# A change to a kernel

A Trainium2 kernel in Tile for eight cores. Each change is traced through the code before it is run; then its result is given, and at the end why.

## The inputs

From the reference program:

~~~python
kernel_name = 'mk_prb_d1_jaxref_r4_d80e76'
~~~

The reference program's inputs, by name, type and shape, before any split over the cores:

~~~text
L0_attn_x: bfloat16 [8, 1024, 256]
L0_attn_Wq: bfloat16 [256, 512]
L0_attn_Wk: bfloat16 [256, 512]
L0_attn_Wv: bfloat16 [256, 256]
L0_attn_Wo: bfloat16 [256, 256]
L0_attn_lambda_q1: bfloat16 [16]
L0_attn_lambda_k1: bfloat16 [16]
L0_attn_lambda_q2: bfloat16 [16]
L0_attn_lambda_k2: bfloat16 [16]
L0_attn_gamma: bfloat16 [256]
L0_attn_beta: bfloat16 [256]
L0_ffn_q_node_w: bfloat16 [15, 256]
L0_ffn_q_node_b: bfloat16 [15]
L0_ffn_q_w1: bfloat16 [16, 256, 64]
L0_ffn_q_b1: bfloat16 [16, 64]
L0_ffn_q_w2: bfloat16 [16, 64, 256]
L0_ffn_q_b2: bfloat16 [16, 256]
L0_ffn_k_node_w: bfloat16 [15, 256]
L0_ffn_k_node_b: bfloat16 [15]
L0_ffn_k_w1: bfloat16 [16, 256, 64]
L0_ffn_k_b1: bfloat16 [16, 64]
L0_ffn_k_w2: bfloat16 [16, 64, 256]
L0_ffn_k_b2: bfloat16 [16, 256]
L0_ffn_v_node_w: bfloat16 [15, 256]
L0_ffn_v_node_b: bfloat16 [15]
L0_ffn_v_w1: bfloat16 [16, 256, 64]
L0_ffn_v_b1: bfloat16 [16, 64]
L0_ffn_v_w2: bfloat16 [16, 64, 256]
L0_ffn_v_b2: bfloat16 [16, 256]
~~~

## The kernel

This version passes the check below.

~~~python
import math
import concourse.bass as bass
from concourse import mybir
from concourse.masks import make_identity
_SH = (("core_a", "core_b", "hbm"), None, None)
def input_shard_spec():
    return {"L0_attn_x": _SH}
BF = mybir.dt.bfloat16
F32 = mybir.dt.float32
OP = mybir.AluOpType
AF = mybir.ActivationFunctionType
AX = mybir.AxisListType
P = 128
BIG = float(2.0**100)
LAMBDA_INIT = 0.8 - 0.6 * math.exp(-0.3 * 11)
ATTN_SCALE = 0.25
SAFE = 68.0
CYCLE_PE_NS = 1390.0
def kernel(tc, ins, outs):
    nc = tc.nc
    from contextlib import ExitStack
    with ExitStack() as ctx:
        _body(ctx, tc, nc, ins, outs[0])
def _body(ctx, tc, nc, ins, out):
    V, S, G, T = nc.vector, nc.scalar, nc.gpsimd, nc.tensor
    const = ctx.enter_context(tc.sbuf_pool(name="const", bufs=1))
    hp = ctx.enter_context(tc.sbuf_pool(name="hid", bufs=1))
    wk = ctx.enter_context(tc.sbuf_pool(name="work", bufs=2))
    pp = ctx.enter_context(tc.sbuf_pool(name="probs", bufs=10))
    psS = ctx.enter_context(tc.psum_pool(name="psS", bufs=3))
    psF = ctx.enter_context(tc.psum_pool(name="psF", bufs=2))
    def A(k):
        t = ins["L0_" + k]
        return t[tuple(slice(None) for _ in t.shape)]
    xr = const.tile([P, 8, 256], BF, name="xr")
    xv = A("attn_x")[0].rearrange("(p t) d -> p t d", t=8)
    wq = hp.tile([P, 2, 512], BF, name="wq", offset=40960)
    wkk = hp.tile([P, 2, 512], BF, name="wkk", offset=43008)
    nc.sync.dma_start(out=xr[:, 0:4, :], in_=xv[:, 0:4, :])
    nc.scalar.dma_start(out=xr[:, 4:8, :], in_=xv[:, 4:8, :])
    nc.sync.dma_start(out=wq[:], in_=A("attn_Wq").rearrange("(ko p) m -> p ko m", p=P))
    nc.scalar.dma_start(out=wkk[:], in_=A("attn_Wk").rearrange("(ko p) m -> p ko m", p=P))
    ident = const.tile([P, P], BF, name="ident")
    make_identity(nc, ident[:])
    wv = const.tile([P, 2, 256], BF, name="wv")
    wo = const.tile([P, 2, 256], BF, name="wo")
    nc.sync.dma_start(out=wv[:], in_=A("attn_Wv").rearrange("(ko p) m -> p ko m", p=P))
    nodes = const.tile([45, 256], BF, name="nodes")
    nbB = const.tile([P, 45], BF, name="nbB")
    lamv = const.tile([P, 4, 16], BF, name="lamv")
    for f, p in enumerate("kvq"):
        nc.sync.dma_start(out=nodes[15 * f : 15 * f + 15, :], in_=A(f"ffn_{p}_node_w"))
        nc.sync.dma_start(out=nbB[:, 15 * f : 15 * f + 15], in_=A(f"ffn_{p}_node_b").partition_broadcast(P))
    for n, k in enumerate(("lambda_q1", "lambda_k1", "lambda_q2", "lambda_k2")):
        nc.sync.dma_start(out=lamv[:, n, :], in_=A("attn_" + k).partition_broadcast(P))
    w1, w2, b2x, lx = {}, {}, {}, {}
    for f, p in enumerate("kvq"):
        w1[f] = const.tile([P, 2, 16, 64], BF, name=f"w1{p}")
        b2x[f] = const.tile([96, 256], BF, name=f"b2x{p}")
        lx[f] = const.tile([96, 1024], BF, name=f"lx{p}")
        for ko in range(2):
            nc.sync.dma_start(
                out=w1[f][:, ko, :, :],
                in_=A(f"ffn_{p}_w1")[:, ko * P : (ko + 1) * P, :].rearrange("l p h -> p l h"),
            )
        if f == 1:
            w2[f] = const.tile([P, 8, 256], BF, name=f"w2{p}")
            nc.sync.dma_start(
                out=w2[f][:], in_=A(f"ffn_{p}_w2").rearrange("l h d -> (l h) d").rearrange("(m p) d -> p m d", p=P)
            )
    gam = const.tile([P, 256], BF, name="gam")
    bet = const.tile([P, 256], BF, name="bet")
    nc.sync.dma_start(out=wo[:], in_=A("attn_Wo").rearrange("(ko p) m -> p ko m", p=P))
    nc.sync.dma_start(out=gam[:], in_=A("attn_gamma").partition_broadcast(P))
    nc.sync.dma_start(out=bet[:], in_=A("attn_beta").partition_broadcast(P))
    ones = const.tile([P, P], BF, name="ones")
    G.memset(ones[:], 1.0)
    mhalf = const.tile([P, 8], F32, name="mhalf")
    G.memset(mhalf[:], -0.5)
    I32 = mybir.dt.int32
    evn = const.tile([P, 2], F32, name="evn")
    id4 = ident[:].rearrange("p (j c) -> p j c", c=32)
    for s in range(2):
        V.tensor_reduce(out=evn[:, s : s + 1], in_=id4[:, :, 16 * s : 16 * s + 16], axis=AX.XY, op=OP.add)
    def rsqrt(out_, var, n, tag):
        v = wk.tile([P, n], F32, name=f"rv{tag}")
        V.tensor_scalar(out=v[:], in0=var, scalar1=1e-5, scalar2=None, op0=OP.add)
        G.tensor_tensor(out=out_, in0=v[:], in1=mhalf[:, 0:n], op=OP.pow)
        return v
    st = const.tile([P, 8, 6], F32, name="st")
    mv = const.tile([P, 8, 2], F32, name="mv")
    rstd = const.tile([P, 8], F32, name="rstd")
    zz = const.tile([P, 3, 8], F32, name="zz")
    std, negm = zz[:, 0, :], zz[:, 1, :]
    nmr = const.tile([P, 8], F32, name="nmr")
    xn = hp.tile([P, 8, 256], BF, name="xn", offset=32768)
    xT = const.tile([P, 2, 1024], BF, name="xT")
    xnT = const.tile([P, 2, 1024], BF, name="xnT")
    epsv = {}
    def ln_stats(h, ts_):
        for t in ts_:
            V.bn_stats(out=st[:, t, :], in_=xr[:, t, :])
        for t in range(4 * h, 4 * h + 4):
            V.bn_aggr(out=mv[:, t, :], in_=st[:, t, :])
        t4 = slice(4 * h, 4 * h + 4)
        epsv[h] = rsqrt(rstd[:, t4], mv[:, t4, 1], 4, "a")
    def ln_apply(h):
        t4 = slice(4 * h, 4 * h + 4)
        if h == 0:
            V.scalar_tensor_tensor(out=nmr[:, t4], in0=mv[:, t4, 0], scalar=-1.0, in1=rstd[:, t4], op0=OP.mult, op1=OP.mult)
        for t in range(4 * h, 4 * h + 4):
            if t % 2 == 0 and h == 0:
                S.activation(out=xn[:, t, :], in_=xr[:, t, :], func=AF.Identity, scale=rstd[:, t : t + 1], bias=nmr[:, t : t + 1])
            else:
                V.tensor_scalar(
                    out=xn[:, t, :], in0=xr[:, t, :], scalar1=mv[:, t, 0:1], scalar2=rstd[:, t : t + 1],
                    op0=OP.subtract, op1=OP.mult,
                )
    def ln_std(h):
        t4 = slice(4 * h, 4 * h + 4)
        V.tensor_tensor(out=std[:, t4], in0=epsv[h][:], in1=rstd[:, t4], op=OP.mult)
    def warm(n):
        ps = psF.tile([P, 512], F32, name="F")
        for _ in range(n):
            T.matmul(ps[:], ident[:], xr[:, 0:2, :].rearrange("p a b -> p (a b)"), start=True, stop=True)
    def tr_half(src, dst, h):
        ps = psF.tile([P, 2, 512], BF, name="F")
        for t in range(4):
            for ko in range(2):
                T.transpose(ps[:, ko, t * P : (t + 1) * P], src[:, 4 * h + t, ko * P : (ko + 1) * P], ident[:])
        V.tensor_copy(out=dst[:, :, h * 512 : (h + 1) * 512], in_=ps[:])
    QT = [const.tile([P, 4, 1024], BF, name=f"QT{s}") for s in range(2)]
    KT = const.tile([P, 4, 1024], BF, name="KT")
    Vx = const.tile([P, 8, 16, 17], BF, name="Vx")
    qm = const.tile([P, 4, 2], F32, name="qm")
    km = const.tile([P, 4], F32, name="km")
    def proj_mm(w, i, h):
        ps = psF.tile([P, 512], F32, name="F")
        for ko in range(2):
            T.matmul(ps[:], w[:, ko, i * P : (i + 1) * P], xnT[:, ko, h * 512 : (h + 1) * 512], start=ko == 0, stop=ko == 1)
        return ps
    def proj_k(i, h, eng=None):
        ps = proj_mm(wkk, i, h)
        dst = KT[:, i, h * 512 : (h + 1) * 512]
        if eng is S:
            S.activation(out=dst, in_=ps[:], func=AF.Copy)
        else:
            V.tensor_copy(out=dst, in_=ps[:])
    def proj_q0(h):
        ps = proj_mm(wq, 0, h)
        sl = slice(h * 512, (h + 1) * 512)
        V.tensor_scalar(out=QT[0][:, 0, sl], in0=ps[:], scalar1=evn[:, 0:1], scalar2=None, op0=OP.mult)
        if h == 0:
            ln_apply(1)
        V.tensor_scalar(out=QT[1][:, 0, sl], in0=ps[:], scalar1=evn[:, 1:2], scalar2=None, op0=OP.mult)
    def proj_q(i, h):
        ps = proj_mm(wq, i, h)
        sl = slice(h * 512, (h + 1) * 512)
        qu = wk.tile([P, 512], BF, name="qu")
        V.tensor_copy(out=qu[:], in_=ps[:])
        for s in range(2):
            G.tensor_scalar(out=QT[s][:, i, sl], in0=qu[:], scalar1=evn[:, s : s + 1], scalar2=1.0, op0=OP.mult, op1=OP.mult)
    bad = const.tile([P, 1], F32, name="bad")
    badi = const.tile([P, 1], I32, name="badi")
    attn_fb = const.tile([P, 8, 256], BF, name="attn_fb")
    grp = const.tile([P, 8], F32, name="grp")
    def score_bound():
        V.tensor_reduce(out=grp[:], in_=ident[:].rearrange("p (g c) -> p g c", c=16), axis=AX.X, op=OP.add)
        for i in range(4):
            for s in range(2):
                V.tensor_reduce(out=qm[:, i, s : s + 1], in_=QT[s][:, i, :], axis=AX.X, op=OP.max, apply_absolute_value=True)
                yield 50
        for i in range(4):
            V.tensor_reduce(out=km[:, i : i + 1], in_=KT[:, i, :], axis=AX.X, op=OP.max, apply_absolute_value=True)
            yield 50
        qx = wk.tile([P, 4], F32, name="qx", bufs=1)
        V.tensor_tensor(out=qx[:], in0=qm[:, :, 0], in1=qm[:, :, 1], op=OP.max)
        V.tensor_tensor(out=qx[:], in0=qx[:], in1=km[:], op=OP.mult)
        px = wk.tile([P, 4, 8], BF, name="px", bufs=1)
        V.tensor_tensor(
            out=px[:], in0=qx[:].unsqueeze(2).to_broadcast([P, 4, 8]), in1=grp[:].unsqueeze(1).to_broadcast([P, 4, 8]), op=OP.mult
        )
        yield 200
        ps = psF.tile([P, 512], F32, name="F")
        T.matmul(ps[:, 0:32], ones[:], px[:].rearrange("p a b -> p (a b)"), start=True, stop=True)
        V.tensor_reduce(out=bad[:], in_=ps[:, 0:32], axis=AX.X, op=OP.max)
        V.tensor_scalar(out=bad[:], in0=bad[:], scalar1=SAFE / ATTN_SCALE, scalar2=None, op0=OP.is_gt)
        V.tensor_copy(out=badi[:], in_=bad[:])
        yield 50
    bound = score_bound()
    def fallback():
        flag = nc.values_load(badi[0:1, 0:1], min_val=0, max_val=1)
        with tc.If(flag > 0):
            with tc.For_i(0, 8, hint_engines=()) as t, tc.For_i(0, 4, hint_engines=()) as i, tc.For_i(0, 4, hint_engines=()) as j:
                for s in range(2):
                    qh = wk.tile([P, P], BF, name="qh")
                    V.tensor_tensor(
                        out=qh[:], in0=QT[s][:, bass.ds(i, 1), bass.ds(t * P, P)].rearrange("p a b -> p (a b)"),
                        in1=grp[:, bass.ds(j * 2 + s, 1)].to_broadcast([P, P]), op=OP.mult,
                    )
                    m2 = wk.tile([P, 2], F32, name="fm2")
                    s2 = wk.tile([P, 2], F32, name="fs2")
                    nm = wk.tile([P, 1], F32, name="nm")
                    pf = wk.tile([P, 1024], BF, name="pf")
                    ssum = wk.tile([P, 1], F32, name="ssum")
                    for done in range(2):
                        for h in range(2):
                            sl = slice(h * 512, (h + 1) * 512)
                            ps = psF.tile([P, 512], F32, name="F")
                            T.matmul(ps[:], qh[:], KT[:, bass.ds(i, 1), sl].rearrange("p a b -> p (a b)"), start=True, stop=True)
                            if not done:
                                V.tensor_reduce(out=m2[:, h : h + 1], in_=ps[:], axis=AX.X, op=OP.max)
                            else:
                                S.activation(out=pf[:, sl], in_=ps[:], func=AF.Exp, bias=nm[:], scale=ATTN_SCALE, accum_out=s2[:, h : h + 1])
                        if not done:
                            V.tensor_tensor(out=nm[:], in0=m2[:, 0:1], in1=m2[:, 1:2], op=OP.max)
                            V.tensor_scalar(out=nm[:], in0=nm[:], scalar1=-ATTN_SCALE, scalar2=None, op0=OP.mult)
                    V.tensor_tensor(out=ssum[:], in0=s2[:, 0:1], in1=s2[:, 1:2], op=OP.add)
                    V.reciprocal(out=ssum[:], in_=ssum[:])
                    if s == 1:
                        V.tensor_tensor(out=ssum[:], in0=ssum[:], in1=lam[:], op=OP.mult)
                    pt = psF.tile([P, 8, P], BF, name="F")
                    for kt in range(8):
                        T.transpose(pt[:, kt, :], pf[:, kt * P : (kt + 1) * P], ident[:])
                    ptS = wk.tile([P, 8, P], BF, name="ptS")
                    V.tensor_copy(out=ptS[:], in_=pt[:])
                    po = psF.tile([P, 512], F32, name="F")
                    for kt in range(8):
                        T.matmul(
                            po[:, 0:16], ptS[:, kt, :], Vx[:, kt, bass.ds(i * 4 + j, 1), 0:16].rearrange("p a b -> p (a b)"),
                            start=kt == 0, stop=kt == 7,
                        )
                    of = wk.tile([P, 16], F32, name=f"of{s}")
                    V.tensor_scalar(out=of[:], in0=po[:, 0:16], scalar1=ssum[:], scalar2=None, op0=OP.mult)
                    if s == 0:
                        of0 = of
                V.tensor_tensor(
                    out=attn_fb[:, bass.ds(t, 1), bass.ds(i * 64 + j * 16, 16)],
                    in0=of0[:].unsqueeze(1), in1=of[:].unsqueeze(1), op=OP.subtract,
                )
    def guard(t0, n, c0, c1):
        V.copy_predicated(
            out=attn[:, t0 : t0 + n, c0:c1], mask=badi[:].unsqueeze(2).to_broadcast([P, n, c1 - c0]), data=attn_fb[:, t0 : t0 + n, c0:c1]
        )
    lam = const.tile([P, 1], F32, name="lam")
    ones3 = const.tile([P, 3, 96], BF, name="ones3")
    RB = const.tile([96, P], BF, name="RB")
    def small_consts():
        id3 = ident[0:96, 0:96].rearrange("p (f c) -> p f c", c=32)
        rbm = wk.tile([96, 1], F32, name="rbm", bufs=1)
        V.tensor_reduce(out=rbm[:], in_=id3[:, 0, 18:25:3], axis=AX.X, op=OP.add)
        V.tensor_scalar(out=RB[:], in0=ones[0:96, :], scalar1=rbm[:], scalar2=None, op0=OP.mult)
        lp = wk.tile([P, 2, 16], F32, name="lp", bufs=1)
        ls = wk.tile([P, 2], F32, name="ls", bufs=1)
        le = wk.tile([P, 2], F32, name="le", bufs=1)
        lv = lamv[:].rearrange("p (a b) d -> p a b d", b=2)
        V.tensor_tensor(out=lp[:], in0=lv[:, :, 0, :], in1=lv[:, :, 1, :], op=OP.mult)
        V.tensor_reduce(out=ls[:], in_=lp[:], axis=AX.X, op=OP.add)
        S.activation(out=le[:], in_=ls[:], func=AF.Exp)
        V.tensor_tensor(out=lam[:], in0=le[:, 0:1], in1=le[:, 1:2], op=OP.subtract)
        V.tensor_scalar(out=lam[:], in0=lam[:], scalar1=LAMBDA_INIT, scalar2=None, op0=OP.add)
    def proj_v(kt2):
        ps = psF.tile([P, 2, 256], F32, name="F")
        for a in range(2):
            kt = 2 * kt2 + a
            for ko in range(2):
                T.matmul(ps[:, a, :], xnT[:, ko, kt * P : (kt + 1) * P], wv[:, ko, :], start=(a == 0 and ko == 0), stop=ko == 1, skip_group_check=True)
        V.tensor_copy(
            out=Vx[:, 2 * kt2 : 2 * kt2 + 2, :, 0:16], in_=ps[:].rearrange("p a (h d) -> p a h d", d=16)
        )
        yield 550
    nwT = const.tile([P, 2, 45], BF, name="nwT")
    cN = const.tile([P, 45], F32, name="cN")
    E = hp.tile([P, 24, 32], BF, name="E", offset=16384)
    E2 = hp.tile([P, 24, 32], BF, name="E2", offset=18432)
    ET = const.tile([96, 1024], BF, name="ET")
    E2T = const.tile([96, 1024], BF, name="E2T")
    rb = const.tile([P, 1024], F32, name="rb")
    pz = const.tile([P, 3, 3, 8], BF, name="pz")
    tf = const.tile([P, 3, 8], F32, name="tf")
    def prep_ffn():
        V.tensor_scalar(out=negm, in0=mv[:, :, 0], scalar1=-1.0, scalar2=None, op0=OP.mult)
        V.tensor_copy(out=zz[:, 2, :], in_=rstd[:])
        V.tensor_copy(out=pz[:, 0], in_=zz[:])
        V.tensor_tensor(out=tf[:], in0=zz[:], in1=pz[:, 0], op=OP.subtract)
        V.tensor_copy(out=pz[:, 1], in_=tf[:])
        V.tensor_tensor(out=tf[:], in0=tf[:], in1=pz[:, 1], op=OP.subtract)
        V.tensor_copy(out=pz[:, 2], in_=tf[:])
        ps = psF.tile([P, 2, 512], BF, name="F")
        for ko in range(2):
            T.transpose(ps[:, ko, 0:45], nodes[:, ko * P : (ko + 1) * P], ident[0:45, 0:45])
        V.tensor_copy(out=nwT[:], in_=ps[:, :, 0:45])
        yield 200, 1
        ps = psF.tile([P, 512], F32, name="F")
        for t in range(8):
            for ko in range(2):
                T.matmul(ps[:, t * 45 : (t + 1) * 45], xT[:, ko, t * P : (t + 1) * P], nwT[:, ko, :], start=(t == 0 and ko == 0), stop=ko == 1, skip_group_check=True)
        for ko in range(2):
            T.matmul(ps[:, 400:445], ones[:], nwT[:, ko, :], start=False, stop=ko == 1, skip_group_check=True)
        V.tensor_copy(out=cN[:], in_=ps[:, 400:445])
        raw = hp.tile([P, 8, 45], F32, name="raw", offset=20480)
        V.tensor_copy(out=raw[:], in_=ps[:, 0:360].rearrange("p (t n) -> p t n", n=45))
        yield 800, 1
        s1 = hp.tile([P, 8, 45], F32, name="s1", offset=0)
        s2 = hp.tile([P, 8, 45], F32, name="s2", offset=2048)
        b8 = lambda a: a.unsqueeze(1).to_broadcast([P, 8, 45])
        b45 = lambda a: a.unsqueeze(2).to_broadcast([P, 8, 45])
        V.tensor_tensor(out=s1[:], in0=b8(nbB[:]), in1=b45(std), op=OP.mult)
        V.tensor_tensor(out=s2[:], in0=b8(cN[:]), in1=b45(negm), op=OP.mult)
        V.tensor_tensor(out=s1[:], in0=s1[:], in1=s2[:], op=OP.add)
        V.tensor_tensor(out=s2[:], in0=raw[:], in1=s1[:], op=OP.add)
        bits = hp.tile([P, 24, 15], F32, name="bits", offset=4096)
        V.tensor_scalar(
            out=bits[:], in0=s2[:].rearrange("p t (f n) -> p (t f) n", n=15), scalar1=0.0, scalar2=None, op0=OP.is_ge
        )
        yield 100, 1
        prev = None
        for lv_ in range(4):
            if lv_ == 3:
                yield 100, 1
            n = 1 << lv_
            cur = hp.tile([P, 24, n, 2], F32, name=f"pl{lv_}", offset=6144 + 2048 * lv_)
            bl = bits[:, :, n - 1 : 2 * n - 1]
            if prev is None:
                V.tensor_copy(out=cur[:, :, :, 1], in_=bl)
                V.tensor_scalar(out=cur[:, :, :, 0], in0=bl, scalar1=-1.0, scalar2=1.0, op0=OP.mult, op1=OP.add)
            else:
                pv = prev[:].rearrange("p g a b -> p g (a b)")
                V.tensor_tensor(out=cur[:, :, :, 1], in0=pv, in1=bl, op=OP.mult)
                V.tensor_tensor(out=cur[:, :, :, 0], in0=pv, in1=cur[:, :, :, 1], op=OP.subtract)
            prev = cur
        sel = prev[:].rearrange("p g a b -> p g (a b)")
        yield 100, 1
        V.tensor_scalar(out=E[:, :, 0:16], in0=sel, scalar1=-1.0, scalar2=None, op0=OP.add)
        E4 = E[:].rearrange("p (t f) c -> p t f c", f=3)
        V.tensor_copy(
            out=E4[:, :, :, 16:25], in_=pz[:].rearrange("p k v t -> p t (k v)").unsqueeze(2).to_broadcast([P, 8, 3, 9])
        )
        V.tensor_copy(out=E4[:, :, :, 25], in_=pz[:, 0, 1, :].unsqueeze(2).to_broadcast([P, 8, 3]))
        sel4 = sel.rearrange("p (t f) l -> p t f l", f=3)
        E24 = E2[:].rearrange("p (t f) c -> p t f c", f=3)
        for r in range(2):
            G.tensor_tensor(
                out=E24[:, :, :, 16 * r : 16 * r + 16], in0=sel4,
                in1=pz[:, r, 0, :].unsqueeze(2).unsqueeze(3).to_broadcast([P, 8, 3, 16]), op=OP.mult,
            )
        yield 100, 2
        for src, dst in ((E, ET), (E2, E2T)):
            ps = psF.tile([P, 1024], BF, name="F")
            for t in range(8):
                T.transpose(ps[0:96, t * P : (t + 1) * P], src[:, 3 * t : 3 * t + 3, :].rearrange("p f c -> p (f c)"), ident[:])
            V.tensor_copy(out=dst[:], in_=ps[0:96, :])
            yield 550, 1
        for h in range(2):
            ps = psF.tile([P, 512], F32, name="F")
            T.matmul(ps[:], RB[:], ET[:, h * 512 : (h + 1) * 512], start=True, stop=True)
            V.tensor_copy(out=rb[:, h * 512 : (h + 1) * 512], in_=ps[:])
            yield 300
    span = [False]
    chs = hp.tile([96, 1024], BF, name="chs", offset=36864)
    cls_ = hp.tile([96, 1024], BF, name="cls", offset=38912)
    def prep_lx():
        for f, p in enumerate("kvq"):
            for r in range(2):
                nc.sync.dma_start(
                    out=lx[f][32 * f + 16 + 3 * r : 32 * f + 17 + 3 * r, :],
                    in_=A(f"ffn_{p}_b1").rearrange("l h -> (l h)").unsqueeze(0),
                )
            G.tensor_scalar(
                out=lx[f][32 * f : 32 * f + 16, :].rearrange("p (l c) -> p l c", c=64),
                in0=ident[32 * f : 32 * f + 16, 32 * f : 32 * f + 16].unsqueeze(2).to_broadcast([16, 16, 64]),
                scalar1=BIG, scalar2=1.0, op0=OP.mult, op1=OP.mult,
            )
        for h in range(2):
            ps = psF.tile([P, 512], F32, name="F")
            sl = slice(h * 512, (h + 1) * 512)
            for f in range(3):
                for ko in range(2):
                    T.matmul(
                        ps[0:96, :], ones3[:, f, :], w1[f][:, ko, 8 * h : 8 * h + 8, :].rearrange("p l h -> p (l h)"),
                        start=f == 0 and ko == 0, stop=f == 2 and ko == 1,
                    )
                if f == 1:
                    span[0] = True
                    yield 1150, 1
            V.tensor_copy(out=chs[:, sl], in_=ps[0:96, :])
            V.tensor_tensor(out=cls_[:, sl], in0=ps[0:96, :], in1=chs[:, sl], op=OP.subtract)
            span[0] = False
            yield 600, 1
        for f in range(3):
            for row, src in ((17, chs), (20, chs), (25, cls_)):
                nc.sync.dma_start(out=lx[f][32 * f + row : 32 * f + row + 1, :], in_=src[32 * f : 32 * f + 1, :])
        yield 50
    FR = mybir.dt.float32r
    hid, hv = [], []
    def alloc_hidden(f):
        if f == 1:
            hv.extend(hp.tile([P, 1024], BF, name=f"hv{m}", offset=2048 * m) for m in range(8))
        else:
            hid[:] = [hp.tile([P, 1024], FR, name=f"hid{f}{m}", offset=4096 * m) for m in range(8)]
    w2f = {}
    def w2_wide(f):
        w2f[f] = const.tile([P, 8, 256], FR, name="w2f")
        G.dma_start(
            out=w2f[f][:], in_=A("ffn_%s_w2" % "kvq"[f]).rearrange("l h d -> (l h) d").rearrange("(m p) d -> p m d", p=P)
        )
    def ffn_hidden(f):
        alloc_hidden(f)
        for m in range(8):
            if f == 2 and m == 3:
                w2_wide(2)
            for h in range(2):
                sl = slice(h * 512, (h + 1) * 512)
                ps = psF.tile([P, 512], F32, name="F")
                for ko in range(2):
                    T.matmul(
                        ps[:], w1[f][:, ko, 2 * m : 2 * m + 2, :].rearrange("p l h -> p (l h)"), xT[:, ko, sl],
                        start=ko == 0, stop=False,
                    )
                T.matmul(ps[:], lx[f][:, m * P : (m + 1) * P], ET[:, sl], start=False, stop=True)
                dst = hv[m] if f == 1 else hid[m]
                V.tensor_scalar(out=dst[:, sl], in0=ps[:], scalar1=0.0, scalar2=None, op0=OP.max)
                yield 820
    qkf = {f: [const.tile([P, 1024], FR, name=f"qk{f}{d}") for d in range(2)] for f in (0, 2)}
    def ffn_out_t(f):
        for d in range(2):
            for h in range(2):
                sl = slice(h * 512, (h + 1) * 512)
                ps = psF.tile([P, 512], F32, name="F")
                span[0] = True
                T.matmul(ps[:], b2x[f][:, d * P : (d + 1) * P], E2T[:, sl], start=True, stop=False)
                for m in range(8):
                    T.matmul(ps[:], w2f[f][:, m, d * P : (d + 1) * P], hid[m][:, sl], start=False, stop=m == 7)
                    if m in (1, 4):
                        yield 800
                if f == 0:
                    V.scalar_tensor_tensor(out=qkf[f][d][:, sl], in0=ps[:], scalar=1.0 / 16.0, in1=rb[:, sl], op0=OP.mult, op1=OP.mult)
                else:
                    V.tensor_copy(out=qkf[f][d][:, sl], in_=ps[:])
                span[0] = False
                yield 800
    vvb = []
    def ffn_out_v(f):
        vvb.append(hp.tile([P, 8, 256], BF, name="vv", offset=40960))
        vv = vvb[0]
        for kt in range(8):
            ps = psF.tile([P, 512], F32, name="F")
            ts_ = slice(kt * P, (kt + 1) * P)
            T.matmul(ps[:, 0:256], E2T[:, ts_], b2x[f][:], start=True, stop=False)
            for m in range(8):
                T.matmul(ps[:, 0:256], hv[m][:, ts_], w2[f][:, m, :], start=False, stop=m == 7)
            V.tensor_scalar(out=vv[:, kt, :], in0=ps[:, 0:256], scalar1=rstd[:, kt : kt + 1], scalar2=None, op0=OP.mult)
            yield 1050
    xb = const.tile([P, 8, 256], F32, name="xb")
    fa = {}
    def fa_scores(t, h):
        ts_ = slice(t * P, (t + 1) * P)
        sl = slice(h * 512, (h + 1) * 512)
        if h == 0:
            fa[t] = {"sc": hp.tile([P, 1024], F32, name=f"sc{t}", offset=16384 + 4096 * (t % 2)), "mx": wk.tile([P, 2], F32, name="mx")}
        ps = psF.tile([P, 512], F32, name="F")
        for d in range(2):
            T.matmul(ps[:], qkf[2][d][:, ts_], qkf[0][d][:, sl], start=d == 0, stop=d == 1)
        V.tensor_scalar(
            out=fa[t]["sc"][:, sl], in0=ps[:], scalar1=1.0, scalar2=None, op0=OP.mult, op1=OP.max, accum_out=fa[t]["mx"][:, h : h + 1]
        )
        if h == 1:
            nm = wk.tile([P, 1], F32, name="nm")
            V.tensor_tensor(out=nm[:], in0=fa[t]["mx"][:, 0:1], in1=fa[t]["mx"][:, 1:2], op=OP.max)
            V.scalar_tensor_tensor(out=nm[:], in0=nm[:], scalar=-1.0, in1=rstd[:, t : t + 1], op0=OP.mult, op1=OP.mult)
            pf = fa[t]["pf"] = wk.tile([P, 1024], BF, name="pf")
            ssum = fa[t]["ssum"] = wk.tile([P, 1], F32, name="fsum", bufs=4)
            S.activation(out=pf[:], in_=fa[t]["sc"][:], func=AF.Exp, bias=nm[:], scale=rstd[:, t : t + 1], accum_out=ssum[:])
        yield 560
    def fa_pt(t):
        pt = psF.tile([P, 8, P], BF, name="F")
        for kt in range(8):
            T.transpose(pt[:, kt, :], fa[t]["pf"][:, kt * P : (kt + 1) * P], ident[:])
        fa[t]["ptS"] = wk.tile([P, 8, P], BF, name="ptS")
        V.tensor_copy(out=fa[t]["ptS"][:], in_=pt[:])
        V.reciprocal(out=fa[t]["ssum"][:], in_=fa[t]["ssum"][:])
        return 550
    def fa_pv(t):
        po = psF.tile([P, 512], F32, name="F")
        for kt in range(8):
            T.matmul(po[:, 0:256], fa[t]["ptS"][:, kt, :], vvb[0][:, kt, :], start=kt == 0, stop=kt == 7)
        V.scalar_tensor_tensor(out=xb[:, t, :], in0=po[:, 0:256], scalar=fa[t]["ssum"][:], in1=xb[:, t, :], op0=OP.mult, op1=OP.add)
        ffn_done[0] = t + 1
        return 1080
    attn = hp.tile([P, 8, 256], BF, name="attn", offset=32768)
    keep = {}
    def qk(u, k0):
        q0, w, i, s = u
        g = 512 // w
        tiles = []
        pss = [psS.tile([P, 2, 512], F32, name="S") for _ in range(2)]
        for a in range(g):
            kt = k0 + a
            for j in range(4):
                r = slice(32 * j, 32 * j + 32)
                T.matmul(
                    pss[j // 2][:, j % 2, a * w : (a + 1) * w], KT[r, i, kt * P : (kt + 1) * P], QT[s][r, i, q0 : q0 + w],
                    start=True, stop=True,
                )
        for jp in range(2):
            pt = pp.tile([P, 2, 512], BF, name="P")
            S.activation(out=pt[:], in_=pss[jp][:], func=AF.Exp, scale=ATTN_SCALE)
            tiles.append(pt)
        return tiles
    def av_piece(u, k0, tiles, first, last):
        q0, w, i, s = u
        nq = w // P
        g = 512 // w
        if first:
            keep["ps"] = psF.tile([P, nq, 4, 17], F32, name="F")
        ps = keep["ps"]
        for a in range(g):
            for j in range(4):
                for qt in range(nq):
                    T.matmul(
                        ps[:, qt, j, :], tiles[j // 2][:, j % 2, a * w + qt * P : a * w + (qt + 1) * P], Vx[:, k0 + a, 4 * i + j, :],
                        start=first and a == 0 and j == 0 and qt == 0, stop=last and a == g - 1, skip_group_check=True,
                    )
        if not last:
            return
        ktend = k0 + g
        src = ps[:]
        if w == 512:
            if ktend == 4:
                keep["part"] = wk.tile([P, 4, 4, 17], F32, name="part")
                V.tensor_copy(out=keep["part"][:], in_=ps[:])
                return
            tot = wk.tile([P, 4, 4, 17], F32, name="tot", bufs=1)
            V.tensor_tensor(out=tot[:], in0=ps[:], in1=keep["part"][:], op=OP.add)
            src = tot[:]
        r = wk.tile([P, nq, 4], F32, name="rcp")
        V.reciprocal(out=r[:], in_=src[:, :, :, 16])
        if s == 1:
            V.tensor_scalar(out=r[:], in0=r[:], scalar1=lam[:], scalar2=None, op0=OP.mult)
        o = wk.tile([P, nq, 4, 16], F32, name=f"o{s}")
        V.tensor_tensor(out=o[:], in0=src[:, :, :, 0:16], in1=r[:].unsqueeze(3).to_broadcast([P, nq, 4, 16]), op=OP.mult)
        if s == 0:
            keep["o0"] = o
        else:
            t0 = q0 // P
            V.tensor_tensor(
                out=attn[:, t0 : t0 + nq, 64 * i : 64 * i + 64].rearrange("p t (h d) -> p t h d", d=16),
                in0=keep["o0"][:], in1=o[:], op=OP.subtract,
            )
            if q0 > 0:
                guard(t0, nq, 64 * i, 64 * i + 64)
    yt = {}
    def final(q0, w):
        t0, n = q0 // P, w // P
        y = yt[q0] = hp.tile([P, n, 256], BF, name=f"y{q0}", offset=36864 + 2 * 256 * t0)
        if q0 == 0:
            guard(0, n, 0, 256)
            yield 50, 1
        aT = wk.tile([P, 2, n, P], BF, name="aT", bufs=1)
        ps = psF.tile([P, 2, n, P], BF, name="F")
        for q in range(n):
            for ko in range(2):
                T.transpose(ps[:, ko, q, :], attn[:, t0 + q, ko * P : (ko + 1) * P], ident[:])
        V.tensor_copy(out=aT[:], in_=ps[:])
        yield 130 * n, 1
        prev = None
        def close(a, yn, l2):
            V.scalar_tensor_tensor(out=y[:, a, :], in0=yn[:], scalar=l2[:], in1=xb[:, t0 + a, :], op0=OP.mult, op1=OP.add)
        for a in range(n):
            ps = psF.tile([P, 256], F32, name="F")
            for ko in range(2):
                T.matmul(ps[:], aT[:, ko, a, :], wo[:, ko, :], start=ko == 0, stop=ko == 1)
            s2 = wk.tile([P, 6], F32, name="st2")
            m2 = wk.tile([P, 2], F32, name="mv2")
            yn = wk.tile([P, 256], F32, name="yn")
            l2 = wk.tile([P, 1], F32, name="l2")
            V.bn_stats(out=s2[:], in_=ps[:])
            V.bn_aggr(out=m2[:], in_=s2[:])
            rsqrt(l2[:], m2[:, 1:2], 1, "b")
            V.scalar_tensor_tensor(out=yn[:], in0=ps[:], scalar=m2[:, 0:1], in1=gam[:], op0=OP.subtract, op1=OP.mult)
            if prev:
                close(*prev)
            prev = (a, yn, l2)
            yield 240, 1
        close(*prev)
        yield 50, 1
    def send(q0, w):
        t0, n = q0 // P, w // P
        ev = hp.tile([P, 8, n * 256], BF, name=f"ev{q0}", offset=2048 * (t0 * 2 if t0 == 0 else {4: 0, 6: 4, 7: 6}[t0]))
        with tc.collective(replica_groups=[list(range(8))], shared_outs=[ev[:]], sems=1) as cc:
            (recv,) = cc.sems
            cc.remote_dma_broadcast_einops(
                ev[:], yt[q0][:].rearrange("p t d -> p (t d)"), remote_sem=recv, repeat="R p f -> S p R f"
            )
            cc.wait_inc(recv, 16, acquire=[ev[:]])
        ov = out[:, :, :].rearrange("r (p t) d -> p r t d", t=8)[:, :, t0 : t0 + n, :]
        last = t0 + n == 8
        for r in range(0, 8, 4):
            for t in range(n):
                eng = nc.scalar if last and r else nc.sync
                eng.dma_start(
                    out=ov[:, r : r + 4, t, :], in_=ev[:, r : r + 4, t * 256 : (t + 1) * 256]
                )
    def run(g):
        for _ in g:
            pass
    def pool_init():
        G.memset(Vx[:, :, :, 16:17], 1.0)
        G.memset(E[:], 0.0)
        G.memset(ones3[:], 0.0)
        for f in range(3):
            G.memset(ones3[:, f, 32 * f : 32 * f + 32], 1.0)
        for f, p in enumerate("kvq"):
            G.memset(lx[f][:], 0.0)
            G.memset(b2x[f][:], 0.0)
            for r in range(2):
                nc.sync.dma_start(out=b2x[f][32 * f + 16 * r : 32 * f + 16 * r + 16, :], in_=A(f"ffn_{p}_b2"))
        G.memset(attn_fb[:], 0.0)
    with tc.manual_schedule(engines={mybir.EngineType.PE, mybir.EngineType.DVE, mybir.EngineType.Pool}):
        ln_stats(0, [0, 1, 2, 3])
        V.bn_stats(out=st[:, 4, :], in_=xr[:, 4, :])
        V.bn_stats(out=st[:, 5, :], in_=xr[:, 5, :])
        ln_apply(0)
        warm(10)
        tr_half(xn, xnT, 0)
        ln_stats(1, [6, 7])
        warm(3)
        proj_k(0, 0, S)
        proj_q0(0)
        pool_init()
        chunks = [(0, 512), (512, 256), (768, 128), (896, 128)]
        ffn_done = [0]
        def background():
            tr_half(xn, xnT, 1)
            yield 550
            yield from proj_v(0)
            proj_k(0, 1)
            yield 600
            for k in range(1, 4):
                yield from proj_v(k)
            small_consts()
            for h in range(2):
                ln_std(h)
            yield 100, 1
            for h in range(2):
                tr_half(xr, xT, h)
                yield 550, 1
            for t in range(8):
                G.tensor_tensor(out=xb[:, t, :], in0=xr[:, t, :], in1=bet[:], op=OP.add)
            yield from prep_ffn()
            w2_wide(0)
            while not lx_ready:
                yield 0, 1
            yield from ffn_hidden(0)
            yield from ffn_out_t(0)
            yield from ffn_hidden(2)
            yield from ffn_out_t(2)
            yield from ffn_hidden(1)
            yield from ffn_out_v(1)
            for t in range(10):
                if t < 8:
                    yield from fa_scores(t, 0)
                if t >= 2:
                    yield fa_pv(t - 2)
                if t < 8:
                    yield from fa_scores(t, 1)
                if 1 <= t <= 8:
                    yield fa_pt(t - 1), int(t > 6)
        due = [0]
        lx_ready = []
        def projections():
            for due[0], key, i, h in (
                (14, 1, 1, 0), (14, 0, 1, 0), (18, 1, 1, 1), (30, None, 0, 0), (30, 1, 2, 0), (30, 0, 2, 0), (34, 1, 2, 1), (43, 1, 3, 0),
                (44, 0, 3, 0), (46, 1, 3, 1), (47, 0, 0, 1), (48, 0, 1, 1), (50, 0, 2, 1), (51, 0, 3, 1),
            ):
                if key is None:
                    yield from prep_lx()
                    lx_ready.append(True)
                elif key:
                    proj_k(i, h)
                elif i == 0:
                    proj_q0(h)
                else:
                    proj_q(i, h)
                yield 600, 1
            due[0] = 52
            for _ in bound:
                yield 50, 1
            yield 0, 1
            checked.append(True)
        def finish(ch):
            yield from final(*ch)
            send(*ch)
        work = []
        for q0, w in chunks:
            for i in range(4):
                for s in range(2):
                    for k0 in range(0, 8, 512 // w):
                        work.append(((q0, w, i, s), k0))
        streams = {"main": [background(), 1], "proj": [projections(), 7]}
        credit = 0.0
        spent = [0.0]
        bursts = []
        group = []
        after = []
        checked = []
        def pick(c):
            order = ["final", "main", "proj"]
            if due[0] - 3 <= c:
                order = ["final", "proj", "main"]
            for name in order:
                if name in streams and streams[name][1] <= c:
                    return name
            return None
        def step(c):
            if checked and not span[0]:
                checked.clear()
                fallback()
                return 0
            name = pick(c)
            if name is None:
                return None
            d = next(streams[name][0], None)
            if d is None:
                del streams[name]
                return 0
            if isinstance(d, tuple):
                streams[name][1] = c + d[1]
                d = d[0]
            spent[0] += d
            return d
        marks = []
        for c, (u, k0) in enumerate(work):
            q0, w, i, s = u
            tiles = qk(u, k0)
            credit += CYCLE_PE_NS
            burst = bursts[0] if bursts and bursts[0][0] <= c else None
            if burst:
                bursts.pop(0)
                for n, (uu, kk, tt) in enumerate(burst[1]):
                    av_piece(uu, kk, tt, n == 0, n == len(burst[1]) - 1)
                    credit -= 420
                uu, kk, _ = burst[1][-1]
                if uu[2] == 3 and uu[3] == 1 and kk + 512 // uu[1] == 8:
                    after.append((uu[0], uu[1], c + 1))
            if credit > 0 and not (burst and len(burst[1]) > 2):
                if after and after[0][2] <= c and after[0][0] + after[0][1] <= ffn_done[0] * P:
                    if "final" not in streams:
                        streams["final"] = [finish(after.pop(0)[:2]), c]
                while credit > 0:
                    d = step(c)
                    if d is None:
                        credit = min(credit, 700.0)
                        break
                    credit -= d
            marks.append((c, int(spent[0]), ffn_done[0]))
            group.append((u, k0, tiles))
            g = 512 // w
            if k0 + g == 8 or (w == 512 and k0 == 3):
                bursts.append((c + 2, group))
                group = []
        print("bg marks", marks[::8], "total", spent[0], "left", {k: sum(1 for _ in v[0]) for k, v in streams.items()})
        for _, group in bursts:
            for n, (uu, kk, tt) in enumerate(group):
                av_piece(uu, kk, tt, n == 0, n == len(group) - 1)
        after.append(chunks[-1])
        for ch in after:
            run(finish(ch[:2]))
~~~

## The check

Each version is built for the chip and then run in the instruction-level simulator with its race detector on. The run must end, and the outputs must be finite and agree with the reference within bounds. A version can fail by a data race, a semaphore race, a deadlock, NaN or inf, wrong values, a read of memory that it has not written, or a refusal by the build. The simulator fills memory that was never written with NaN and refuses most reads of bytes that still belong to an earlier tile. Tile gives a tile its slot at its first write; tiles of one tag take their slots in the order in which the code first writes them, while other ready work may be reordered; a deadlock over slots is found when the kernel is built.

## Change 1, to the kernel above

~~~diff
--- before.py
+++ after.py
@@ -96,20 +96,23 @@
     xn = hp.tile([P, 8, 256], BF, name="xn", offset=32768)
     xT = const.tile([P, 2, 1024], BF, name="xT")
     xnT = const.tile([P, 2, 1024], BF, name="xnT")
-    epsv = {}
-    def ln_stats(h, ts_):
-        for t in ts_:
-            V.bn_stats(out=st[:, t, :], in_=xr[:, t, :])
-        for t in range(4 * h, 4 * h + 4):
-            V.bn_aggr(out=mv[:, t, :], in_=st[:, t, :])
-        t4 = slice(4 * h, 4 * h + 4)
-        epsv[h] = rsqrt(rstd[:, t4], mv[:, t4, 1], 4, "a")
+    epsv = const.tile([P, 8], F32, name="epsv")
+    def ln_stats(h, pairs):
+        for p0, raw in pairs:
+            if raw:
+                for t in (p0, p0 + 1):
+                    V.bn_stats(out=st[:, t, :], in_=xr[:, t, :])
+            for t in (p0, p0 + 1):
+                V.bn_aggr(out=mv[:, t, :], in_=st[:, t, :])
+            t2 = slice(p0, p0 + 2)
+            V.tensor_scalar(out=epsv[:, t2], in0=mv[:, t2, 1], scalar1=1e-5, scalar2=None, op0=OP.add)
+            G.tensor_tensor(out=rstd[:, t2], in0=epsv[:, t2], in1=mhalf[:, 0:2], op=OP.pow)
     def ln_apply(h):
         t4 = slice(4 * h, 4 * h + 4)
-        if h == 0:
-            V.scalar_tensor_tensor(out=nmr[:, t4], in0=mv[:, t4, 0], scalar=-1.0, in1=rstd[:, t4], op0=OP.mult, op1=OP.mult)
         for t in range(4 * h, 4 * h + 4):
             if t % 2 == 0 and h == 0:
+                t2 = slice(t, t + 2)
+                V.scalar_tensor_tensor(out=nmr[:, t2], in0=mv[:, t2, 0], scalar=-1.0, in1=rstd[:, t2], op0=OP.mult, op1=OP.mult)
                 S.activation(out=xn[:, t, :], in_=xr[:, t, :], func=AF.Identity, scale=rstd[:, t : t + 1], bias=nmr[:, t : t + 1])
             else:
                 V.tensor_scalar(
@@ -118,7 +121,7 @@
                 )
     def ln_std(h):
         t4 = slice(4 * h, 4 * h + 4)
-        V.tensor_tensor(out=std[:, t4], in0=epsv[h][:], in1=rstd[:, t4], op=OP.mult)
+        V.tensor_tensor(out=std[:, t4], in0=epsv[:, t4], in1=rstd[:, t4], op=OP.mult)
     def warm(n):
         ps = psF.tile([P, 512], F32, name="F")
         for _ in range(n):
@@ -484,9 +487,11 @@
         po = psF.tile([P, 512], F32, name="F")
         for kt in range(8):
             T.matmul(po[:, 0:256], fa[t]["ptS"][:, kt, :], vvb[0][:, kt, :], start=kt == 0, stop=kt == 7)
+            if kt == 3:
+                yield 520
         V.scalar_tensor_tensor(out=xb[:, t, :], in0=po[:, 0:256], scalar=fa[t]["ssum"][:], in1=xb[:, t, :], op0=OP.mult, op1=OP.add)
         ffn_done[0] = t + 1
-        return 1080
+        yield 520
     attn = hp.tile([P, 8, 256], BF, name="attn", offset=32768)
     keep = {}
     def qk(u, k0):
@@ -617,14 +622,14 @@
                 nc.sync.dma_start(out=b2x[f][32 * f + 16 * r : 32 * f + 16 * r + 16, :], in_=A(f"ffn_{p}_b2"))
         G.memset(attn_fb[:], 0.0)
     with tc.manual_schedule(engines={mybir.EngineType.PE, mybir.EngineType.DVE, mybir.EngineType.Pool}):
-        ln_stats(0, [0, 1, 2, 3])
-        V.bn_stats(out=st[:, 4, :], in_=xr[:, 4, :])
-        V.bn_stats(out=st[:, 5, :], in_=xr[:, 5, :])
+        ln_stats(0, [(0, True), (2, True)])
         ln_apply(0)
-        warm(10)
+        warm(8)
         tr_half(xn, xnT, 0)
-        ln_stats(1, [6, 7])
-        warm(3)
+        for t in range(4, 8):
+            V.bn_stats(out=st[:, t, :], in_=xr[:, t, :])
+        ln_stats(1, [(4, False), (6, False)])
+        warm(2)
         proj_k(0, 0, S)
         proj_q0(0)
         pool_init()
@@ -661,7 +666,7 @@
                 if t < 8:
                     yield from fa_scores(t, 0)
                 if t >= 2:
-                    yield fa_pv(t - 2)
+                    yield from fa_pv(t - 2)
                 if t < 8:
                     yield from fa_scores(t, 1)
                 if 1 <= t <= 8:
@@ -683,9 +688,9 @@
                 else:
                     proj_q(i, h)
                 yield 600, 1
-            due[0] = 52
+            due[0] = 0
             for _ in bound:
-                yield 50, 1
+                yield 50, 2
             yield 0, 1
             checked.append(True)
         def finish(ch):
~~~

### Trace

1. The diff, hunk by hunk.
- `epsv` changes from a dict of work tiles to a const tile `[P, 8]` F32. `ln_stats(h, pairs)` now works per pair, writing `st`, `mv`, `epsv`, and `rstd` through `G.tensor_tensor(... mhalf[:, 0:2], op=OP.pow)`.
- `ln_apply` computes `nmr` per pair, just before each ScalarE activation.
- `ln_std` reads `epsv[:, t4]`.
- `fa_pv` becomes a generator that yields at `kt == 3` while its psF tile `po` (tag F, 2 slots) is open; its caller uses `yield from`.
- The prologue has new pair lists, moved `bn_stats` calls, and `warm(8)`/`warm(2)`.
- `projections`: `due[0] = 52` becomes 0, and `yield 50, 1` becomes `yield 50, 2` around `bound`. This moves the writes of `qm`, `km`, `bad`, `badi` and the call of `fallback()`.

2. LayerNorm statistics. `ln_stats(0, [(0, True), (2, True)])` writes `st` 0 to 3, `mv` 0 to 3, `epsv` 0:2 and 2:4, then `rstd` 0:2 and 2:4. For the second half, `for t in range(4, 8): V.bn_stats` fills `st` 4 to 7 before `ln_stats(1, [(4, False), (6, False)])` aggregates them. `mhalf` is memset before either call. Shapes are `[P, 2]` on all three operands of the pow, all in SBUF, so the GpSimd ban on PSUM does not apply. `std` later reads `epsv[:, t4]`, and all eight columns are written by then. These are the same numbers as before; closed.

3. `nmr`. Activations run for t = 0 and t = 2 only. `t2` is 0:2, then 2:4, and column t is written on the line before the activation that reads it. `rstd` 0:2 is written by GpSimd and read by VectorE and ScalarE; these are ordinary tile accesses whose semaphores Tile generates. Does half 1 read `nmr`? No, it takes the `tensor_scalar` branch. Closed.

4. `fa_pv`. Can an open `po` starve the two F slots? During the pause an `av_piece` burst takes the other slot and finishes with it inside one burst (to `part`, `tot` or `o`). `final` evacuates each F tile before its next yield. `ffn_out_t` already pauses with one F tile open. At most one other tile is open at a time, so no slot cycle follows. `ffn_done[0] = t + 1` still follows the write of `xb`. One concern remains: the pause does not set `span[0]`, so `fallback()` could be placed inside an open group. That depends on when `checked` is set, which needs the schedule below.

5. The work list. Chunk (0, 512) has 8 units of 8 `k0` values: indices 0 to 63. Chunk (512, 256) has g = 2 and 4 values per unit: unit i=0, s=0 is 64 to 67, and i=0, s=1 is 68 to 71. A group closes at c = 3, 7, 11, and so on, and is queued as `bursts.append((c + 2, group))`, so bursts fall at c = 5, 9, 13, ..., 73. Each has four entries, so `not (burst and len(burst[1]) > 2)` allows no stream steps in cycles with c mod 4 = 1 (from 5).

6. When does `bound` start? `for due[0], key, i, h in` sets `due` and runs the item at once, so the next item gets priority at the previous item's due minus 3. While main sleeps on its `, 1` yields, proj fills in:
- Items 1, 2, 3 run at c = 7, 8, 10.
- `prep_lx` pieces run at 11, 12, 14, 15, 16, and `lx_ready` is set at 16.
- From c = 18 main is in `ffn_hidden`, whose yields are plain numbers, so main is always eligible and proj moves only by priority.
- Items 5 to 8 run at 27, 28, 30 (29 is a burst cycle) and 31.
- Due 43 gives 40 for item 9. Item 10 is at 42 (41 is a burst), 11 at 43, 12 at 44, 13 at 46 (45 is a burst), 14 at 47.
- Due 51 gives priority at 48, where the loop ends, `due[0]` is set and the first `next` of `bound` runs.

7. Is credit positive at each needed cycle? The largest step here is 820, so credit stays above -820 after stepping. A burst cycle adds 1390 - 1680 = -290, giving above -1110, and the next cycle adds 1390, giving above 280. Any other cycle starts above 570. So every non-burst cycle takes at least one step, and proj is first when awake.

8. The yields of `score_bound`: 8 for `qm`, 4 for `km`, one `yield 200`, one final `yield 50`, 14 in all. `V.tensor_copy(out=badi[:], in_=bad[:])` runs in the 14th `next`, after the 13th yield.
- Before: `yield 50, 1` gives 48, 50, 51, 52, 54, 55, 56, 58, 59, 60, 62, 63, 64, 66. `badi` is written at c = 66.
- After: `yield 50, 2` gives 48, 50, 52, ..., all even, so no burst cycle interferes. The 13th is at 72 and the 14th at 48 + 26 = 74. `badi` is written at c = 74.
- `due[0] = 0` cannot advance this, since priority was already held from c = 48.

9. Who reads `badi` first? `av_piece` ends with `if q0 > 0: guard(t0, nq, 64 * i, 64 * i + 64)` when s = 1. The first such unit is (512, 256, 0, 1), indices 68 to 71, queued as (73, group). At c = 73 its last piece issues `V.copy_predicated(... mask=badi[:].unsqueeze(2)...)`. In the old code 66 precedes 73. Now 73 precedes 74, and no stream step runs at c = 73.

10. Is there another writer of `badi`? It is a const tile, `badi = const.tile([P, 1], I32, name="badi")`. `pool_init` memsets `attn_fb` but not `badi`, and the only write is the one in `score_bound`. Tile orders a read after writes already traced; here no write precedes the read in the code, so no dependency can make the guard wait. VectorE is under `manual_schedule`, and the Trainium skill describes its queue as strict FIFO, so the guard precedes the write there as well. The tile does not even have a slot at that read, since a slot comes at first write. The mask is therefore never-written memory.

11. Remaining places. `bound` ends at c = 76, and `checked` is appended at 78 (77 is a burst). Main still has `ffn_out_t(2)`, `ffn_hidden(1)` and `ffn_out_v(1)` before the fa stage, so `fallback()` lands ahead of any `fa_pv`; the doubt in step 4 closes. `fallback()` also comes after the guard at 73, so a true flag would miss that block, but the unwritten mask is met first.

12. Weighing. LayerNorm, `nmr` and the split `fa_pv` hold up. The slowed `bound` moves the only write of `badi` from cycle 66 to 74, one cycle past the guard at 73. The order is fixed by the Python trace, so it is certain on every schedule. The forecast is a read of a never-written tile, with a refusal at build over the slotless tile as the lesser alternative.

Verdict before the run: it reads memory that it has not written, or goes out of bounds (chance of passing: 4 in 100).

### Result

The version read memory that it had not written, or went out of bounds.

~~~text
concourse.bass_interp.WorkerFailure: Worker process crashed during simulation: 1 (exit code 1), 2 (exit code 1), 3 (exit code 1), 4 (exit code 1), 5 (exit code 1), 6 (exit code 1), 7 (exit code 1), 8 (exit code 1)
Worker 1 raised RuntimeError: Attempt to read data for sbuf tensor badi_185 (id: 46) accessed memory that's uninitialized
(The other workers' errors are in this exception's `raised`, and on stderr.)
~~~

## Trying a fix

Steps 8 to 10 found it: `badi_185` is the const tile `badi`, read by the first `guard` at cycle 73, while `yield 50, 2` moves its only write to cycle 74. The write must again be issued before that guard, so the stride returns to one cycle; `due[0] = 0` is harmless.

~~~diff
--- before.py
+++ after.py
@@ -691,5 +691,5 @@
             due[0] = 0
             for _ in bound:
-                yield 50, 2
+                yield 50, 1
             yield 0, 1
             checked.append(True)
~~~

With a stride of one, the write of `badi` falls at cycle 66 again, seven before the guard at 73, and `checked` can be set at 68. The main stream is unchanged up to the fa stage, so `fallback()` keeps its earlier place. The remaining risk is a fault hidden so far: the split `fa_pv` holding an F slot over its pause, or the pairwise statistics. Both looked sound in the trace, so a pass is expected. Chance of passing: 92 in 100.

The patched version passed the check.

The run confirms that issuing the `badi` write before the guard clears the fault; the patched version was not run on a chip. The patch cures the order and also restores the earlier place of `fallback()`. It gives up the two-cycle spacing of `score_bound`. Spacing only a few resumptions would be another place, if both the write and `fallback()` stay ahead of the guard. No run tested the split `fa_pv` or the pairwise statistics alone.

## Why change 1 failed

The rule is the check's: a version can fail by a read of memory that it has not written. That the read leads follows from the code's emission order, which `manual_schedule` keeps on VectorE. Before the change, the stride of one kept both the mask's write and `fallback()` ahead of the first guard.

A chip would be exposed too (not run): `copy_predicated` would use leftover SBUF bytes as its mask, and nonzero ones would replace `attn` by `attn_fb`, memset to 0.0.

The trace in hindsight. The forecast was right. Steps 8 and 9 decided it, and they hold.

Step 10, "does not even have a slot at that read": by the message, the simulator ran the read. That settles step 12's doubt about a build refusal.

Step 11, "Main still has `ffn_out_t(2)`", is false. By c = 78 main has spent over 50,000 from `ffn_hidden(0)` on, and `ffn_out_t(2)` ends at 45,440, so main is inside `ffn_hidden(1)`. The conclusion stands: the fa stage is still ahead.

Step 11's second fault, `fallback()` emitted after the guard, is absent from the patched version, where `checked` is appended at 68.

To carry over. When a change respaces or reprioritizes a generator that feeds a hand-scheduled instruction stream, recount the cycle of each tile's first write against the first read emitted from another path, here `badi` against the first `guard`.
